# A change to a kernel

A Trainium2 kernel in Tile for eight cores. Each change is traced through the code before it is run; then its result is given, and at the end why.

## The inputs

From the reference program:

~~~python
kernel_name = 'mk_recurrent_d1_jaxref_r8_866521'
~~~

The reference program's inputs, by name, type and shape, before any split over the cores:

~~~text
L0_attn_x: bfloat16 [4, 1024, 128]
L0_attn_w_qkv: bfloat16 [384, 128]
L0_attn_b_qkv: bfloat16 [384]
L0_attn_w_lepe: bfloat16 [128, 1, 3]
L0_attn_b_lepe: bfloat16 [128]
L0_ffn_g_shared: bfloat16 [128]
L0_ffn_W1_s: bfloat16 [2, 128, 512]
L0_ffn_b1_s: bfloat16 [2, 512]
L0_ffn_W2_s: bfloat16 [2, 512, 128]
L0_ffn_b2_s: bfloat16 [2, 128]
L0_ffn_g_routed: bfloat16 [128]
L0_ffn_W1_r: bfloat16 [8, 128, 512]
L0_ffn_b1_r: bfloat16 [8, 512]
L0_ffn_W2_r: bfloat16 [8, 512, 128]
L0_ffn_b2_r: bfloat16 [8, 128]
L0_ffn_centroids: bfloat16 [128, 8]
~~~

## The kernel

This version passes the check below.

~~~python
import numpy as np
import ml_dtypes
from contextlib import ExitStack
from concourse import bass, mybir
AF = mybir.ActivationFunctionType
ALU = mybir.AluOpType
AX = mybir.AxisListType
F32 = mybir.dt.float32
BF16 = mybir.dt.bfloat16
I32 = mybir.dt.int32
C = 128
NK = 8
NQ = 4
NH = 16
NG = 4
NR = 8
CAP = 64
SHIFT = 75.0
CAP_MAX = CAP + 0.5
RS_MAX = 2.5e30
AVW = 5
def input_shard_spec():
    return {"L0_attn_x": (("core_a", "core_b"), None, None)}
def _tables():
    n = np.arange(1024, dtype=np.float32)[:, None]
    div = np.exp(np.arange(0, 8, 2, dtype=np.float32) * (-np.log(10000.0) / 8)).astype(np.float32)
    ang = (n * div).astype(np.float32)
    sin, cos = np.sin(ang), np.cos(ang)
    cs = np.repeat(cos, 2, axis=1)
    sn = np.repeat(sin, 2, axis=1)
    sn[:, 0::2] *= -1.0
    tok = np.arange(128)[:, None] * 4 + np.arange(4)[None, :]
    out = np.zeros((2, 128, 194), np.float32)
    ind = np.zeros((2, 3, 512), ml_dtypes.bfloat16)
    for h in range(2):
        order = np.concatenate([tok + 512 * h, tok + 512 * (1 - h)], axis=1)
        kc, ks = cs[order], sn[order]
        out[h, :, 0:64] = kc.reshape(128, 64)
        out[h, :, 64:128] = ks.reshape(128, 64)
        sc = np.float32(1.0 / np.sqrt(8.0))
        out[h, :, 128:160] = (kc[:, :4] * sc).reshape(128, 32)
        out[h, :, 160:192] = (ks[:, :4] * sc).reshape(128, 32)
        out[h, :, 192] = float(h == 1)
        out[h, :, 193] = float(h == 0)
        own = (tok + 512 * h).T.reshape(512)
        ind[h, 0] = own != 0
        ind[h, 1] = own != 1023
        ind[h, 2] = 1.0
    con = np.concatenate([np.eye(128), np.triu(np.ones((128, 128)), 1), np.tile(np.arange(1, CAP + 1), (128, 1))], axis=1)
    return out, ind, con.astype(ml_dtypes.bfloat16)
def kernel(tc, ins, outs):
    nc = tc.nc
    x = ins["L0_attn_x"]
    out = outs[0]
    tab_np, ind_np, con_np = _tables()
    tab_d = nc.inline_tensor(tab_np, name="rope_tab")
    ind_d = nc.inline_tensor(ind_np, name="lepe_ind")
    con_d = nc.inline_tensor(con_np, name="const_tab")
    def after(a, b):
        tc.add_manual_dep(a.ins, b.ins.name, mybir.DependencyInfo(mybir.DependencyClass.NoSync, mybir.DependencyReason.DATA), reason="order")
    def order(*insts):
        for a, b in zip(insts[1:], insts):
            after(a, b)
    pid = nc.sync.partition_id()
    half = pid % 2
    oth = 1 - half
    es = ExitStack()
    with es:
        P = es.enter_context(tc.sbuf_pool(name="const", bufs=1))
        W2 = es.enter_context(tc.sbuf_pool(name="work", bufs=2))
        PP = es.enter_context(tc.sbuf_pool(name="pp", bufs=6))
        PS = es.enter_context(tc.psum_pool(name="ps", bufs=3))
        PA = es.enter_context(tc.psum_pool(name="pa", bufs=1))
        def sbank(shape, dt, name):
            return PS.tile(shape, dt, name=name, tag="s")
        def abank(shape, dt, name):
            return PA.tile(shape, dt, name=name, tag="a")
        def mbank(shape, dt, name):
            return PA.tile(shape, dt, name=name, tag="m")
        x_sb = P.tile([128, NK, C], BF16, name="x_sb")
        xf = x[0, :, :]
        nc.sync.dma_start(out=x_sb[:, 0:4, :], in_=xf[bass.ds(half * 512, 512), :].rearrange("(p t) c -> p t c", t=4))
        nc.sync.dma_start(out=x_sb[:, 4:8, :], in_=xf[bass.ds(oth * 512, 512), :].rearrange("(p t) c -> p t c", t=4))
        con = P.tile([128, 256 + CAP], BF16, name="con")
        nc.scalar.dma_start(out=con[:], in_=con_d[:, :])
        ident, tri, iota = con[:, 0:128], con[:, 128:256], con[:, 256:256 + CAP]
        wq_sb = P.tile([128, 3, C], BF16, name="wq_sb")
        nc.scalar.dma_start(out=wq_sb[:], in_=ins["L0_attn_w_qkv"][:, :].rearrange("(s p) c -> p s c", p=128))
        brow = P.tile([128, 256], BF16, name="brow")
        nc.vector.memset(brow[:], 0.0)
        nc.scalar.dma_start(out=brow[0:1, :], in_=ins["L0_attn_b_qkv"][0:256].unsqueeze(0))
        cent = P.tile([128, 8], BF16, name="cent")
        nc.scalar.dma_start(out=cent[:], in_=ins["L0_ffn_centroids"][:, :])
        vrow = P.tile([42, C], BF16, name="vrow")
        nc.scalar.dma_start(out=vrow[0:8, :], in_=ins["L0_ffn_b1_s"][:, :].rearrange("e (k h) -> (e k) h", h=128))
        nc.scalar.dma_start(out=vrow[40:41, :], in_=ins["L0_ffn_g_shared"][:].unsqueeze(0))
        nc.sync.dma_start(out=vrow[41:42, :], in_=ins["L0_ffn_g_routed"][:].unsqueeze(0))
        nc.sync.dma_start(out=vrow[8:40, :], in_=ins["L0_ffn_b1_r"][:, :].rearrange("e (k h) -> (e k) h", h=128))
        w1 = P.tile([128, 10, 512], BF16, name="w1")
        w2 = P.tile([128, 10, 4, C], BF16, name="w2")
        nc.sync.dma_start(out=w1[:, 0:2, :], in_=ins["L0_ffn_W1_s"][:, :, :].rearrange("e c h -> c e h"))
        tab = P.tile([128, 194], F32, name="tab")
        nc.sync.dma_start(out=tab[:], in_=tab_d[bass.ds(half, 1), :, :].rearrange("o p f -> (o p) f"))
        nc.sync.dma_start(out=w1[:, 2:6, :], in_=ins["L0_ffn_W1_r"][0:4, :, :].rearrange("e c h -> c e h"))
        nc.sync.dma_start(out=w1[:, 6:10, :], in_=ins["L0_ffn_W1_r"][4:8, :, :].rearrange("e c h -> c e h"))
        lrow = P.tile([128, 5], BF16, name="lrow")
        nc.sync.dma_start(out=lrow[:, 0:3], in_=ins["L0_attn_w_lepe"][:, 0, :])
        nc.sync.dma_start(out=lrow[:, 3:4], in_=ins["L0_attn_b_lepe"][:].unsqueeze(1))
        nc.sync.dma_start(out=lrow[:, 4:5], in_=ins["L0_attn_b_qkv"][256:384].unsqueeze(1))
        nc.sync.dma_start(out=w2[:, 0:2, :, :], in_=ins["L0_ffn_W2_s"][:, :, :].rearrange("e (k h) c -> h e k c", h=128))
        nc.sync.dma_start(out=w2[:, 2:10, :, :], in_=ins["L0_ffn_W2_r"][:, :, :].rearrange("e (k h) c -> h e k c", h=128))
        b2 = P.tile([128, C], BF16, name="b2")
        nc.gpsimd.memset(b2[:], 0.0)
        nc.sync.dma_start(out=b2[0:8, :], in_=ins["L0_ffn_b2_r"][:, :])
        nc.sync.dma_start(out=b2[8:10, :], in_=ins["L0_ffn_b2_s"][:, :])
        indt = P.tile([128, 512], BF16, name="indt")
        nc.gpsimd.memset(indt[:], 0.0)
        nc.sync.dma_start(out=indt[0:3, :], in_=ind_d[bass.ds(half, 1), :, :].rearrange("o p f -> (o p) f"))
        nc.scalar.preload_act_table_set("natural_log_exp_and_others")
        ones0 = P.tile([128, 128], BF16, name="ones0")
        nc.vector.memset(ones0[:], 0.0)
        nc.vector.memset(ones0[0:1, :], 1.0)
        ones = P.tile([128, 128], BF16, name="ones")
        nc.vector.memset(ones[:], 1.0)
        kaug = [P.tile([128, NK, 4, 32], BF16, name=f"kaug{g}") for g in range(NG)]
        qaug = [P.tile([128, NQ, 4, 32], BF16, name=f"qaug{g}") for g in range(NG)]
        kT = [P.tile([128, NK, C], BF16, name=f"kT{g}") for g in range(NG)]
        qT = [P.tile([128, 4, 512], BF16, name=f"qT{g}") for g in range(NG)]
        sel = P.tile([128, NQ, NR, 128], BF16, name="sel")
        vaug = P.tile([128, NK, NH + AVW - 1, 9], BF16, name="vaug")
        gate = P.tile([128, NQ, 16], BF16, name="gate")
        gT = P.tile([128, NQ, C], BF16, name="gT")
        def zero(eng, ap):
            eng.memset(ap.bitcast(F32), 0.0)
        zero(nc.vector, sel[:].rearrange("p t e s -> p (t e s)"))
        zero(nc.vector, qT[0][:].rearrange("p h q -> p (h q)"))
        for g in range(NG):
            nc.gpsimd.memset(qaug[g][:, :, :, 24:32], 0.0)
            nc.gpsimd.memset(kaug[g][:, :, :, 24:32], 1.0)
        nc.gpsimd.memset(gate[:], 1.0)
        nc.gpsimd.memset(vaug[:, :, 0:NH, 8:9], 1.0)
        nc.gpsimd.memset(vaug[:, :, NH:, :], 0.0)
        nc.gpsimd.memset(gT[:], 0.0)
        xT_ps = abank([128, NQ, C], BF16, "xT_ps")
        for t in range(NQ):
            nc.tensor.transpose(xT_ps[:, t, :], x_sb[:, t, :], ident)
        xT = P.tile([128, NQ, C], BF16, name="xT")
        nc.scalar.copy(xT[:], xT_ps[:])
        wt_ps = mbank([128, 3, C], BF16, "wt_ps")
        for s in range(3):
            nc.tensor.transpose(wt_ps[:, s, :], wq_sb[:, s, :], ident)
        wT = P.tile([128, 384], BF16, name="wT")
        nc.scalar.copy(wT[:], wt_ps[:].rearrange("p s c -> p (s c)"))
        k_ps = sbank([128, NK, C], F32, "k_ps")
        q_ps = sbank([128, NQ, C], F32, "q_ps")
        for b in range(2):
            nc.tensor.matmul(k_ps[:, 4 * b:4 * b + 4, :], lhsT=ones0[:], rhs=brow[:, 128:256].unsqueeze(1).to_broadcast([128, 4, 128]), start=True, stop=False, skip_group_check=True)
        nc.tensor.matmul(q_ps[:], lhsT=ones0[:], rhs=brow[:, 0:128].unsqueeze(1).to_broadcast([128, 4, 128]), start=True, stop=False, skip_group_check=True)
        eps2 = float(np.finfo(np.float32).eps)
        st = P.tile([128, NK, 6], F32, name="st")
        sa = P.tile([128, 12], F32, name="sa")
        sd = P.tile([128, NK], F32, name="sd")
        sv = P.tile([128, NK], F32, name="sv")
        lnv = P.tile([128, 12], F32, name="lnv")
        r = P.tile([128, 12], F32, name="r")
        nb = P.tile([128, 12], F32, name="nb")
        xn = P.tile([128, NK, C], BF16, name="xn")
        xr = P.tile([128, NQ, C], BF16, name="xr")
        xnT = P.tile([128, NK, C], BF16, name="xnT")
        xrS = P.tile([128, NQ, C], BF16, name="xrS")
        for t in range(NK):
            nc.vector.bn_stats(out=st[:, t, :], in_=x_sb[:, t, :])
        nc.vector.tensor_tensor(out=sd[:], in0=st[:, :, 1], in1=st[:, :, 4], op=ALU.subtract)
        nc.vector.tensor_tensor(out=sv[:], in0=st[:, :, 2], in1=st[:, :, 5], op=ALU.add)
        nc.vector.scalar_tensor_tensor(out=sd[:], in0=sd[:], scalar=32.0, in1=sd[:], op0=ALU.mult, op1=ALU.mult)
        nc.vector.tensor_tensor(out=sa[:, 0:8], in0=st[:, :, 1], in1=st[:, :, 4], op=ALU.add)
        nc.vector.tensor_tensor(out=sv[:], in0=sd[:], in1=sv[:], op=ALU.add)
        nc.vector.tensor_scalar(out=lnv[:, 0:8], in0=sv[:], scalar1=1.0 / 128, scalar2=1e-5, op0=ALU.mult, op1=ALU.add)
        nc.vector.tensor_scalar(out=lnv[:, 8:12], in0=sv[:, 0:4], scalar1=(1.0 + eps2) / 128, scalar2=1e-5 * eps2, op0=ALU.mult, op1=ALU.add)
        nc.vector.tensor_copy(sa[:, 8:12], sa[:, 0:4])
        nc.scalar.activation(lnv[:], lnv[:], AF.Ln)
        nc.scalar.activation(r[:], lnv[:], AF.Exp, scale=-0.5)
        nb_i = nc.vector.scalar_tensor_tensor(out=nb[:], in0=sa[:], scalar=-0.5, in1=r[:], op0=ALU.mult, op1=ALU.mult)
        for t in range(NK):
            if t < 5:
                xn_i = nc.vector.tensor_scalar(out=xn[:, t, :], in0=x_sb[:, t, :], scalar1=r[:, t:t + 1], scalar2=nb[:, t:t + 1], op0=ALU.mult, op1=ALU.add)
            else:
                nc.scalar.activation(xn[:, t, :], x_sb[:, t, :], AF.Identity, bias=nb[:, t:t + 1], scale=r[:, t:t + 1])
        for t in range(NQ):
            xr_last = nc.gpsimd.tensor_scalar(out=xr[:, t, :], in0=x_sb[:, t, :], scalar1=r[:, 8 + t:9 + t], scalar2=nb[:, 8 + t:9 + t], op0=ALU.mult, op1=ALU.add)
        xt_ps = sbank([128, 2, NK, C], BF16, "xt_ps")
        for t in range(NK):
            nc.tensor.transpose(xt_ps[:, t // 4, t % 4, :], xn[:, t, :], ident)
        xnT_i = nc.vector.tensor_copy(xnT[:, 0:4, :], xt_ps[:, 0, 0:4, :])
        xnT_a = nc.scalar.copy(xnT[:, 4:8, :], xt_ps[:, 1, 0:4, :])
        k_mm = []
        for t in range(4):
            nc.tensor.matmul(q_ps[:, t, :], lhsT=xnT[:, t, :], rhs=wT[:, 0:128], start=False, stop=True, skip_group_check=True)
        for t in range(NK):
            k_mm.append(nc.tensor.matmul(k_ps[:, t, :], lhsT=xnT[:, t, :], rhs=wT[:, 128:256], start=False, stop=True, skip_group_check=True))
        phk = P.tile([128, NK, NH, 8], F32, name="phk")
        phq = P.tile([128, NQ, NH, 8], F32, name="phq")
        ek = P.tile([128, NK, C], F32, name="ek")
        eq = P.tile([128, NQ, C], F32, name="eq")
        exps = []
        exps.append(nc.scalar.activation(eq[:], q_ps[:], AF.Exp))
        exps.append(nc.scalar.activation(ek[:], k_ps[:], AF.Exp))
        vt_ps = mbank([128, 42], BF16, "vt_ps")
        nc.tensor.transpose(vt_ps[:], vrow[:], ident[0:42, 0:42])
        fcols = P.tile([128, 42], F32, name="fcols")
        fc_i = nc.vector.tensor_copy(fcols[:], vt_ps[:])
        lg = mbank([128, 5, 8], F32, "lg")
        for t in range(NQ):
            nc.tensor.matmul(lg[:, t, :], lhsT=xT[:, t, :], rhs=cent[:], start=True, stop=True)
        nc.tensor.matmul(lg[:, 4, :], lhsT=ones[:], rhs=cent[:], start=True, stop=True)
        lcs = P.tile([128, 8], F32, name="lcs")
        sg = P.tile([128, NQ, 8], F32, name="sg")
        m8 = P.tile([128, NQ, 8], F32, name="m8")
        ss = P.tile([128, NQ], F32, name="ss")
        lt = P.tile([128, NQ, 8], F32, name="lt")
        mask = P.tile([128, NQ, 8], BF16, name="mask")
        posm = P.tile([128, NQ, 8], BF16, name="posm")
        d = [nb_i, fc_i, xn_i]
        d.append(nc.vector.tensor_copy(lcs[:], lg[:, 4, :]))
        d.append(nc.vector.tensor_tensor(out=lt[:], in0=lcs[:].unsqueeze(1).to_broadcast([128, NQ, 8]), in1=nb[:, 0:4].unsqueeze(2).to_broadcast([128, NQ, 8]), op=ALU.mult))
        d.append(nc.vector.tensor_tensor(out=sg[:], in0=lg[:, 0:4, :], in1=r[:, 0:4].unsqueeze(2).to_broadcast([128, NQ, 8]), op=ALU.mult))
        d.append(nc.vector.tensor_tensor(out=sg[:], in0=sg[:], in1=lt[:], op=ALU.add))
        d.append(xnT_i)
        sg_i = nc.scalar.activation(sg[:], sg[:], AF.Exp, scale=-1.0)
        order(sg_i, xnT_a, *exps)
        d.append(nc.vector.tensor_scalar_add(sg[:], sg[:], 1.0))
        d.append(nc.vector.reciprocal(sg[:], sg[:]))
        for t in range(NQ):
            d.append(nc.vector.max(out=m8[:, t, :], in_=sg[:, t, :]))
        d.append(nc.vector.tensor_tensor(out=mask[:], in0=sg[:], in1=m8[:, :, 1:2].to_broadcast([128, NQ, 8]), op=ALU.is_ge))
        pos_ps = mbank([128, NQ, 8], F32, "pos_ps")
        pos_i = nc.tensor.matmul(pos_ps[:], lhsT=tri, rhs=mask[:], start=True, stop=True)
        after(k_mm[4], pos_i)
        d.append(nc.vector.tensor_reduce(out=ss[:], in_=sg[:], axis=AX.X, op=ALU.add))
        d.append(nc.vector.reciprocal(ss[:], ss[:]))
        d.append(nc.vector.scalar_tensor_tensor(out=posm[:], in0=pos_ps[:], scalar=1.0, in1=mask[:], op0=ALU.add, op1=ALU.mult))
        d.append(nc.vector.tensor_scalar_min(eq[:], eq[:], 1.0))
        d.append(nc.vector.scalar_tensor_tensor(out=phq[:].rearrange("p t h d -> p t (h d)"), in0=q_ps[:], scalar=1.0, in1=eq[:], op0=ALU.add, op1=ALU.max))
        def build_sel(o):
            return nc.vector.tensor_tensor(out=sel[:, o::2, :, CAP * o:CAP * o + CAP], in0=iota.unsqueeze(1).unsqueeze(1).to_broadcast([128, 2, NR, CAP]), in1=posm[:, o::2, :].unsqueeze(3).to_broadcast([128, 2, NR, CAP]), op=ALU.is_equal)
        d.append(build_sel(0))
        xr_ps = abank([128, NQ, C], BF16, "xr_ps")
        for t in range(NQ):
            nc.tensor.transpose(xr_ps[:, t, :], xr[:, t, :], ident)
        d.append(nc.vector.tensor_scalar(out=xrS[:], in0=xr_ps[:], scalar1=fcols[:, 40:41], scalar2=None, op0=ALU.mult))
        d.append(build_sel(1))
        hts = [P.tile([128, 4, 512], BF16, name=f"ht{e}") for e in range(2)]
        htr = [P.tile([128, 4, 4 * CAP], BF16, name=f"htr{e}") for e in range(NR)]
        gelus = []
        def up_shared(e, cp):
            hp = sbank([128, 2, 512], F32, "hp")
            for j in range(2):
                c = 2 * cp + j
                nc.tensor.matmul(hp[:, j, :], lhsT=w1[:, e, 128 * c:128 * c + 128], rhs=xrS[:].rearrange("p t c -> p (t c)"), start=True, stop=True)
            for j in range(2):
                c = 2 * cp + j
                i = nc.scalar.activation(hts[e][:, c, :], hp[:, j, :], AF.Gelu, bias=fcols[:, 4 * e + c:4 * e + c + 1])
                if not gelus:
                    for x_ in exps:
                        after(i, x_)
                gelus.append(i)
        for g in range(1, NG):
            zero(nc.gpsimd, qT[g][:].rearrange("p h q -> p (h q)"))
        es.enter_context(tc.manual_schedule(engines={mybir.EngineType.PE, mybir.EngineType.Activation}))
        d.append(nc.vector.tensor_tensor(out=sg[:], in0=sg[:], in1=mask[:], op=ALU.mult))
        d.append(nc.vector.tensor_tensor(out=gate[:, :, 0:8], in0=sg[:], in1=ss[:].unsqueeze(2).to_broadcast([128, NQ, 8]), op=ALU.mult))
        xg = P.tile([128, NQ, NR, CAP], BF16, name="xg")
        def gather(t):
            o = CAP * (t % 2)
            xg_ps = (abank if t >= 2 else mbank)([128, NR, CAP], F32, "xg_ps")
            nc.tensor.matmul(xg_ps[:], lhsT=xr[:, t, :], rhs=sel[:, t, :, o:o + CAP], start=True, stop=True)
            d.append(nc.vector.tensor_scalar(out=xg[:, t, :, :], in0=xg_ps[:], scalar1=fcols[:, 41:42], scalar2=None, op0=ALU.mult))
        up_shared(0, 0)
        up_shared(0, 1)
        gather(0)
        gather(2)
        up_shared(1, 0)
        gather(1)
        gather(3)
        up_shared(1, 1)
        d.append(nc.vector.tensor_scalar_min(ek[:], ek[:], 1.0))
        d.append(nc.vector.scalar_tensor_tensor(out=phk[:].rearrange("p t h d -> p t (h d)"), in0=k_ps[:], scalar=1.0, in1=ek[:], op0=ALU.add, op1=ALU.max))
        order(*d)
        for o in range(2):
            part = sel[:, o::2, :, CAP * o:CAP * o + CAP]
            nc.gpsimd.tensor_tensor(out=part, in0=part, in1=gate[:, o::2, 0:8].unsqueeze(3).to_broadcast([128, 2, NR, CAP]), op=ALU.mult)
        def up_routed(e):
            hp = sbank([128, 4, 4 * CAP], F32, "hr")
            for c in range(4):
                nc.tensor.matmul(hp[:, c, :], lhsT=w1[:, 2 + e, 128 * c:128 * c + 128], rhs=xg[:, :, e, :], start=True, stop=True)
            for c in range(4):
                j = 8 + 4 * e + c
                gelus.append(nc.scalar.activation(htr[e][:, c, :], hp[:, c, :], AF.Gelu, bias=fcols[:, j:j + 1]))
        def norms(ph, nt):
            sq = P.tile([128, nt, NH, 8], F32, name=f"sq{nt}")
            n2 = P.tile([128, nt, NH], F32, name=f"n2_{nt}")
            nc.gpsimd.tensor_tensor(out=sq[:], in0=ph[:], in1=ph[:], op=ALU.mult)
            nc.vector.tensor_reduce(out=n2[:], in_=sq[:], axis=AX.X, op=ALU.add)
            return n2
        nk = norms(phk, NK)
        nq = norms(phq, NQ)
        mkb = P.tile([128, NH], BF16, name="mkb")
        nc.vector.tensor_reduce(out=mkb[:], in_=nk[:].rearrange("p t h -> p h t"), axis=AX.X, op=ALU.max)
        def norm_a():
            mk_ps = mbank([16, 128], BF16, "mk_ps")
            nc.tensor.transpose(mk_ps[:], mkb[:], ident)
            mkx = P.tile([16, 1], F32, name="mkx")
            nc.vector.tensor_reduce(out=mkx[:], in_=mk_ps[:], axis=AX.X, op=ALU.max)
            nc.vector.tensor_scalar(out=mkd[:], in0=ident[0:16, 0:16], scalar1=mkx[:], scalar2=1.01 / 8, op0=ALU.mult, op1=ALU.mult)
        mkd = P.tile([16, 16], BF16, name="mkd")
        z = P.tile([128, NQ, NH], F32, name="z")
        y0 = P.tile([128, NQ, NH], F32, name="y0")
        yi = P.tile([128, NQ, NH], F32, name="yi")
        def norm_b():
            mb_ps = mbank([128, NH], F32, "mb_ps")
            nc.tensor.matmul(mb_ps[:], lhsT=ones[0:16, :], rhs=mkd[:], start=True, stop=True)
            nc.vector.tensor_tensor(out=z[:], in0=nq[:], in1=mb_ps[:].unsqueeze(1).to_broadcast([128, NQ, NH]), op=ALU.mult)
            nc.vector.tensor_scalar(out=y0[:].bitcast(I32), in0=z[:].bitcast(I32), scalar1=0.5, scalar2=float(0x1FBD1DF5), op0=ALU.mult, op1=ALU.add)
            nc.vector.reciprocal(yi[:], y0[:])
            nc.vector.tensor_tensor(out=yi[:], in0=yi[:], in1=z[:], op=ALU.mult)
            nc.vector.tensor_tensor(out=y0[:], in0=y0[:], in1=yi[:], op=ALU.add)
        def rope(ph, nt, tco, aug, is_q, g):
            src = ph[:, :, 4 * g:4 * g + 4, :]
            t1 = W2.tile([128, nt, 4, 8], F32, name=f"t1_{nt}")
            t2 = W2.tile([128, nt, 4, 8], F32, name=f"t2_{nt}")
            ct = tab[:, tco:tco + nt * 8].rearrange("p (t d) -> p t d", d=8).unsqueeze(2).to_broadcast([128, nt, 4, 8])
            so = tco + nt * 8
            stt = tab[:, so:so + nt * 8].rearrange("p (t d) -> p t d", d=8).unsqueeze(2).to_broadcast([128, nt, 4, 8])
            for par in range(2):
                i = nc.gpsimd.tensor_tensor(out=t2[:, :, :, par::2], in0=src[:, :, :, 1 - par::2], in1=stt[:, :, :, par::2], op=ALU.mult)
            nc.vector.tensor_tensor(out=t1[:], in0=src, in1=ct, op=ALU.mult)
            nc.vector.tensor_tensor(out=t1[:], in0=t1[:], in1=t2[:], op=ALU.add)
            ho = (0, 8) if is_q else (0, 16)
            lo = 16 if is_q else 8
            nc.vector.tensor_copy(aug[:, :, :, ho[0]:ho[0] + 8], t1[:])
            nc.vector.tensor_tensor(out=aug[:, :, :, lo:lo + 8], in0=t1[:], in1=aug[:, :, :, 0:8], op=ALU.subtract)
            return nc.gpsimd.tensor_copy(aug[:, :, :, ho[1]:ho[1] + 8], aug[:, :, :, 0:8])
        def dve_k(g):
            return rope(phk, NK, 0, kaug[g], False, g)
        def dve_q(g):
            return rope(phq, NQ, 128, qaug[g], True, g)
        def dve_m(g):
            nc.vector.tensor_scalar(out=qaug[g][:, :, :, 24], in0=y0[:, :, 4 * g:4 * g + 4], scalar1=-0.5, scalar2=SHIFT, op0=ALU.mult, op1=ALU.add)
        held = {}
        def bank_of(name, shape, dt, bank=mbank):
            if name not in held:
                held[name] = bank(shape, dt, name)
            return held[name]
        def pe_k(g, part, bank=mbank):
            ktp = bank_of(f"ktp{g}", [128, NK, C], BF16, bank)
            for t in range(4 * part, 4 * part + 4):
                nc.tensor.transpose(ktp[:, t, :], kaug[g][:, t, :, :].rearrange("p h d -> p (h d)"), ident)
            if part == 1:
                nc.vector.tensor_copy(kT[g][:], ktp[:])
        def pe_q(g, bank=mbank):
            qtp = bank_of(f"qtp{g}", [128, NQ, C], BF16, bank)
            for t in range(NQ):
                nc.tensor.transpose(qtp[:, t, :], qaug[g][:, t, :, :].rearrange("p h d -> p (h d)"), ident)
            for h in range(4):
                hs = slice(32 * h, 32 * h + 32)
                j = nc.vector.tensor_copy(qT[g][hs, h, :], qtp[hs, :, :].rearrange("p t c -> p (t c)"))
            return j
        selT = P.tile([128, NQ, NR, 128], BF16, name="selT")
        def sel_trans(t, b):
            stp = bank_of(f"stp{t}", [128, NR, 128], BF16)
            for e in range(4 * b, 4 * b + 4):
                nc.tensor.transpose(stp[:, e, :], sel[:, t, e, :], ident)
            if b == 1:
                nc.vector.tensor_copy(selT[:, t, :, :], stp[:])
        up_routed(0)
        up_routed(1)
        v_ps = sbank([128, NK, C], F32, "v_ps")
        for t in range(NK):
            nc.tensor.matmul(v_ps[:, t, :], lhsT=xnT[:, t, :], rhs=wT[:, 256:384], start=True, stop=True)
        dve_q(0)
        dve_k(0)
        up_routed(2)
        up_routed(3)
        norm_a()
        up_routed(4)
        pe_k(0, 0, abank)
        pe_k(0, 1, abank)
        norm_b()
        for g in range(NG):
            dve_m(g)
        for b in range(2):
            nc.vector.tensor_copy(vaug[:, 4 * b:4 * b + 4, 0:NH, 0:8], v_ps[:, 4 * b:4 * b + 4, :].rearrange("p t (h d) -> p t h d", d=8))
        up_routed(5)
        up_routed(6)
        dve_mark = pe_q(0)
        up_routed(7)
        dve_k(1)
        pool_mark = dve_q(1)
        for g in (2, 3):
            dve_k(g)
            dve_q(g)
        xh = P.tile([128, NQ, C], F32, name="xh")
        wl = P.tile([128, 3, C], BF16, name="wl")
        vecT = P.tile([128, C], BF16, name="vecT")
        lep = P.tile([128, NQ, C], F32, name="lep")
        facc = P.tile([128, NQ, C], F32, name="facc")
        sh3 = P.tile([128, 2, C], BF16, name="sh3")
        yg = P.tile([128, NR, 2, C], BF16, name="yg")
        def gates():
            gp = mbank([16, NQ, C], BF16, "gp")
            for t in range(NQ):
                nc.tensor.transpose(gp[:, t, :], gate[:, t, :], ident)
            nc.vector.tensor_copy(gT[0:16, :, :], gp[:])
            for t in range(NQ):
                i = nc.gpsimd.tensor_scalar(out=xh[:, t, :], in0=x_sb[:, t, :], scalar1=r[:, t:t + 1], scalar2=nb[:, t:t + 1], op0=ALU.mult, op1=ALU.add)
                after(i, pool_mark)
        def down(e, tp):
            y = bank_of(f"y{e // 2}", [128, 2, 2, C], F32)
            for c in range(4):
                nc.tensor.matmul(y[:, e % 2, tp, :], lhsT=htr[e][:, c, 128 * tp:128 * tp + 128], rhs=w2[:, 2 + e, c, :], start=(c == 0), stop=(c == 3))
            if e % 2 == 1 and tp == 1:
                nc.vector.tensor_copy(yg[:, e - 1:e + 1, :, :], y[:])
        def ffn_sum(t, part):
            fp = bank_of("fps", [128, NQ, C], F32)
            if part == 0:
                nc.tensor.matmul(fp[:, t, :], lhsT=gT[:, t, :], rhs=b2[:], start=True, stop=False)
            if part < 2:
                for c in range(4):
                    nc.tensor.matmul(fp[:, t, :], lhsT=hts[part][:, c, 128 * t:128 * t + 128], rhs=w2[:, part, c, :], start=False, stop=False)
            else:
                for e in range(4 * part - 8, 4 * part - 4):
                    nc.tensor.matmul(fp[:, t, :], lhsT=selT[:, t, e, :], rhs=yg[:, e, t // 2, :], start=False, stop=(e == NR - 1))
        def silu_a():
            nc.vector.tensor_tensor(out=facc[:], in0=held["fps"][:], in1=xh[:], op=ALU.add)
        def silu_b():
            sl = P.tile([128, NQ, C], F32, name="sl")
            nc.scalar.activation(sl[:], facc[:], AF.Tanh, scale=0.5)
            nc.vector.scalar_tensor_tensor(out=facc[:], in0=sl[:], scalar=1.0, in1=facc[:], op0=ALU.add, op1=ALU.mult)
            nc.vector.scalar_tensor_tensor(out=lep[:], in0=lep[:], scalar=0.5, in1=facc[:], op0=ALU.mult, op1=ALU.mult)
            nc.vector.tensor_tensor(out=lep[:], in0=lep[:], in1=x_sb[:, 0:4, :], op=ALU.add)
        wlf = P.tile([128, 5], F32, name="wlf")
        wv = P.tile([128, 3, C], BF16, name="wv")
        vec = P.tile([128, C], BF16, name="vec")
        def lepe_w():
            i = nc.vector.tensor_copy(wlf[:], lrow[:])
            after(i, dve_mark)
            bl, bv = wlf[:, 3:4], wlf[:, 4:5]
            for d in range(3):
                nc.vector.tensor_scalar(out=wv[:, d, :], in0=wq_sb[:, 2, :], scalar1=wlf[:, d:d + 1], scalar2=None, op0=ALU.mult)
            after(nc.gpsimd.memset(vec[:], 0.0), pool_mark)
            nc.vector.tensor_tensor(out=vec[:, 0:1], in0=bv, in1=wlf[:, 0:1], op=ALU.mult)
            nc.vector.tensor_tensor(out=vec[:, 1:2], in0=bv, in1=wlf[:, 2:3], op=ALU.mult)
            tmp = P.tile([128, 1], F32, name="ltmp")
            nc.vector.scalar_tensor_tensor(out=tmp[:], in0=wlf[:, 1:2], scalar=1.0, in1=bv, op0=ALU.add, op1=ALU.mult)
            nc.vector.tensor_tensor(out=vec[:, 2:3], in0=tmp[:], in1=bl, op=ALU.add)
            for i in (nc.gpsimd.tensor_copy(sh3[:, 0, 1:128], xnT[:, 3, 0:127]),
                      nc.gpsimd.tensor_copy(sh3[:, 1, 0:127], xnT[:, 0, 1:128]),
                      nc.gpsimd.tensor_tensor(out=sh3[:, 0, 0:1], in0=xnT[:, 7, 127:128], in1=tab[:, 192:193], op=ALU.mult),
                      nc.gpsimd.tensor_tensor(out=sh3[:, 1, 127:128], in0=xnT[:, 4, 0:1], in1=tab[:, 193:194], op=ALU.mult)):
                after(i, pool_mark)
        def lepe_t():
            lp = mbank([128, 4, C], BF16, "lp")
            for d in range(3):
                nc.tensor.transpose(lp[:, d, :], wv[:, d, :], ident)
            nc.tensor.transpose(lp[:, 3, :], vec[:], ident)
            nc.vector.tensor_copy(wl[:], lp[:, 0:3, :])
            nc.vector.tensor_copy(vecT[:], lp[:, 3, :])
        def lepe(t):
            lps = bank_of("lps", [128, NQ, C], F32)
            left = sh3[:, 0, :] if t == 0 else xnT[:, t - 1, :]
            right = sh3[:, 1, :] if t == 3 else xnT[:, t + 1, :]
            nc.tensor.matmul(lps[:, t, :], lhsT=left, rhs=wl[:, 0, :], start=True, stop=False)
            nc.tensor.matmul(lps[:, t, :], lhsT=xnT[:, t, :], rhs=wl[:, 1, :], start=False, stop=False)
            nc.tensor.matmul(lps[:, t, :], lhsT=right, rhs=wl[:, 2, :], start=False, stop=False)
            nc.tensor.matmul(lps[:, t, :], lhsT=indt[:, 128 * t:128 * t + 128], rhs=vecT[:], start=False, stop=True)
            if t == 3:
                nc.vector.tensor_copy(lep[:], lps[:])
        def part(f, *a):
            return lambda: f(*a)
        chunks = [part(pe_k, 1, 0), part(pe_k, 1, 1), None, part(pe_q, 1), None]
        chunks += [part(sel_trans, t, b) for t in range(2) for b in range(2)]
        chunks += [part(pe_k, 2, 0), part(pe_k, 2, 1), part(pe_q, 2)]
        chunks += [part(sel_trans, t, b) for t in range(2, 4) for b in range(2)]
        chunks += [part(pe_k, 3, 0), part(pe_k, 3, 1), part(pe_q, 3), gates]
        chunks += [part(down, e, tp) for e in range(NR) for tp in range(2)]
        chunks += [lepe_w, lepe_t] + [part(lepe, t) for t in range(NQ)]
        chunks += [part(ffn_sum, t, q) for t in range(NQ) for q in range(4)]
        chunks += [silu_a, None, silu_b]
        ov = out[:, :, :].rearrange("b s c -> (b s) c").rearrange("(r p t) c -> p r t c", r=8, t=4)
        unit = 0
        mines = [P.tile([128, 2 * C + 2], BF16, name=f"mine{ph}") for ph in range(2)]
        everys = [P.tile([128, 8, 2 * C + 2], BF16, name=f"every{ph}") for ph in range(2)]
        rss = P.tile([128, 2, NG, 2, 4], F32, name="rss")
        bad = P.tile([128, 4], F32, name="bad")
        atts = [P.tile([128, 2, NH, 8], F32, name=f"att{ph}") for ph in range(2)]
        def combine(ph, c0, c1):
            tl = slice(2 * ph, 2 * ph + 2)
            cs = slice(c0, c1)
            af = atts[ph][:].rearrange("p t h d -> p t (h d)")[:, :, cs]
            nc.vector.scalar_tensor_tensor(out=af, in0=af, scalar=0.5, in1=facc[:, tl, cs], op0=ALU.mult, op1=ALU.mult)
            nc.vector.tensor_tensor(out=mines[ph][:, 0:2 * C].rearrange("p (t c) -> p t c", c=C)[:, :, cs], in0=af, in1=lep[:, tl, cs], op=ALU.add)
        def send(ph):
            every = everys[ph]
            with tc.collective(replica_groups=[list(range(8))], shared_outs=[every[:]], sems=1) as cc:
                (recv,) = cc.sems
                cc.remote_dma_broadcast_einops(every[:], mines[ph][:], remote_sem=recv, repeat="R p f -> S p R f")
                cc.wait_inc(recv, 16, acquire=[every[:]])
            nc.sync.dma_start(out=ov[:, :, 2 * ph:2 * ph + 2, :], in_=every[:, :, 0:2 * C].rearrange("p r (t c) -> p r t c", c=C))
        def unsafe_sums(k):
            nc.vector.tensor_reduce(out=bad[:, k:k + 1], in_=rss[:].rearrange("p a g t h -> p (a g) (t h)")[:, 4 * k:4 * k + 4 , :], axis=AX.XY, op=ALU.max)
            nc.vector.tensor_scalar(out=bad[:, k:k + 1], in0=bad[:, k:k + 1], scalar1=RS_MAX, scalar2=None, op0=ALU.is_ge)
        ready = []
        units = [(ph, g, kc) for ph in range(2) for g in range(NG) for kc in range(NK)]
        sc, pr, avs = {}, {}, {}
        def qk(u):
            ph, g, kc = units[u]
            sc[u] = sbank([128, 4, 256], F32, "s")
            for h in (0, 2, 1, 3):
                hs = slice(64 * (h // 2), 64 * (h // 2) + 64)
                nc.tensor.matmul(sc[u][:, h, :], lhsT=kT[g][hs, kc, :], rhs=qT[g][hs, h, 256 * ph:256 * ph + 256], start=True, stop=True)
        def expo(u):
            pr[u] = PP.tile([128, 4, 256], BF16, name="p")
            i = nc.scalar.activation(pr[u][:], sc[u][:], AF.Exp)
            if u == 0 and not avs:
                for x_ in gelus:
                    after(i, x_)
        def rescale(u):
            ph, g, kc = units[u]
            av = avs[u // NK]
            rs = rss[:, ph, g, :, :]
            nc.vector.reciprocal(rs, av[:, :, :, 0, 8])
            nc.vector.tensor_tensor(out=atts[ph][:, :, 4 * g:4 * g + 4, :], in0=av[:, :, :, 0, 0:8], in1=rs.unsqueeze(3).to_broadcast([128, 2, 4, 8]), op=ALU.mult)
        def values(u, again=False):
            ph, g, kc = units[u]
            if kc == 0:
                avs[u // NK] = abank([128, 2, 4, AVW, 9], F32, "av")
            av = avs[u // NK]
            for h in range(4):
                for t in range(2):
                    nc.tensor.matmul(av[:, t, h, :, :], lhsT=pr[u][:, h, 128 * t:128 * t + 128], rhs=vaug[:, kc, 4 * g + h:4 * g + h + AVW, :], start=(kc == 0 and h == 0 and t == 0), stop=(kc == NK - 1), skip_group_check=True)
            if again:
                if kc == NK - 1:
                    rescale(u)
                return
            if u < len(chunks) and chunks[u]:
                chunks[u]()
            if u + 1 == len(chunks):
                combine(0, 0, C)
                nc.gpsimd.memset(mines[0][:, 2 * C:], 0.0)
                send(0)
                if ready:
                    combine(1, 0, 32 * len(ready))
            if kc == NK - 1:
                rescale(u)
                if ph == 1:
                    ready.append(g)
                    if u + 1 >= len(chunks):
                        combine(1, 32 * g, 32 * g + 32)
        qk(0)
        qk(1)
        for u in range(0, len(units), 2):
            expo(u)
            expo(u + 1)
            if u + 2 < len(units):
                qk(u + 2)
                qk(u + 3)
            values(u)
            values(u + 1)
            if u == 48:
                unsafe_sums(0)
                nc.vector.tensor_reduce(out=bad[:, 2:3], in_=posm[:].rearrange("p t e -> p (t e)"), axis=AX.X, op=ALU.max)
                nc.vector.tensor_scalar(out=bad[:, 2:3], in0=bad[:, 2:3], scalar1=CAP_MAX, scalar2=None, op0=ALU.is_gt)
                nc.vector.tensor_tensor(out=bad[:, 3:4], in0=bad[:, 0:1], in1=bad[:, 2:3], op=ALU.max)
        unsafe_sums(1)
        nc.vector.tensor_tensor(out=mines[1][:, 2 * C:], in0=bad[:, 1:2].to_broadcast([128, 2]), in1=bad[:, 3:4].to_broadcast([128, 2]), op=ALU.max)
        send(1)
        fl = P.tile([128, 1], BF16, name="fl")
        nc.vector.tensor_reduce(out=fl[:], in_=everys[1][:, :, 2 * C], axis=AX.X, op=ALU.max)
        fl_ps = mbank([1, 1], F32, "fl_ps")
        nc.tensor.matmul(fl_ps[:], lhsT=fl[:], rhs=ones[:, 0:1], start=True, stop=True)
        fli = P.tile([1, 1], I32, name="fli")
        nc.vector.tensor_copy(fli[:], fl_ps[:])
        redo = nc.values_load(fli[0:1, 0:1], min_val=0, max_val=128)
        with tc.If(redo > 0, preferred_fallthrough_block=False):
            held.clear()
            xrR = P.tile([128, NQ, C], BF16, name="xrR")
            xr2_ps = abank([128, NQ, C], BF16, "xr2_ps")
            for t in range(NQ):
                nc.tensor.transpose(xr2_ps[:, t, :], xr[:, t, :], ident)
            nc.vector.tensor_scalar(out=xrR[:], in0=xr2_ps[:], scalar1=fcols[:, 41:42], scalar2=None, op0=ALU.mult)
            f2 = mbank([128, NQ, C], F32, "fps2")
            for t in range(NQ):
                nc.tensor.matmul(f2[:, t, :], lhsT=gT[:, t, :], rhs=b2[:], start=True, stop=False)
                for e in range(2):
                    for c in range(4):
                        nc.tensor.matmul(f2[:, t, :], lhsT=hts[e][:, c, 128 * t:128 * t + 128], rhs=w2[:, e, c, :], start=False, stop=(e == 1 and c == 3))
            nc.vector.tensor_tensor(out=facc[:], in0=f2[:], in1=xh[:], op=ALU.add)
            for e in range(NR):
                hd = W2.tile([128, 4, 512], BF16, name="hd")
                for cp in range(2):
                    hp = sbank([128, 2, 512], F32, "hp")
                    for j in range(2):
                        c = 2 * cp + j
                        nc.tensor.matmul(hp[:, j, :], lhsT=w1[:, 2 + e, 128 * c:128 * c + 128], rhs=xrR[:].rearrange("p t c -> p (t c)"), start=True, stop=True)
                    for j in range(2):
                        c = 2 * cp + j
                        nc.scalar.activation(hd[:, c, :], hp[:, j, :], AF.Gelu, bias=fcols[:, 8 + 4 * e + c:9 + 4 * e + c])
                yd = mbank([128, NQ, C], F32, "yd")
                for t in range(NQ):
                    for c in range(4):
                        nc.tensor.matmul(yd[:, t, :], lhsT=hd[:, c, 128 * t:128 * t + 128], rhs=w2[:, 2 + e, c, :], start=(c == 0), stop=(c == 3))
                yw = W2.tile([128, NQ, C], F32, name="yw")
                nc.vector.tensor_tensor(out=yw[:], in0=yd[:], in1=gate[:, :, e:e + 1].to_broadcast([128, NQ, C]), op=ALU.mult)
                nc.vector.tensor_tensor(out=facc[:], in0=facc[:], in1=yw[:], op=ALU.add)
            for t in range(NQ):
                lepe(t)
            silu_b()
            mx = P.tile([128, NQ, NH], F32, name="mx")
            for g in range(NG):
                nc.vector.memset(qaug[g][:, :, :, 24:25], 0.0)
                pe_q(g)
                held.clear()
                for t in range(NQ):
                    for h in range(4):
                        hs = slice(64 * (h // 2), 64 * (h // 2) + 64)
                        sq_ps = sbank([128, 2, 512], F32, "sq_ps")
                        for b in range(2):
                            nc.tensor.matmul(sq_ps[:, b, :], lhsT=qT[g][hs, h, 128 * t:128 * t + 128], rhs=kT[g][hs, 4 * b:4 * b + 4, :], start=True, stop=True)
                        nc.vector.tensor_reduce(out=mx[:, t, 4 * g + h:4 * g + h + 1], in_=sq_ps[:], axis=AX.XY, op=ALU.max)
                nc.vector.tensor_scalar(out=qaug[g][:, :, :, 24], in0=mx[:, :, 4 * g:4 * g + 4], scalar1=-1.0, scalar2=None, op0=ALU.mult)
                pe_q(g)
                held.clear()
            for u in range(len(units)):
                qk(u)
                expo(u)
                values(u, True)
            for ph in range(2):
                combine(ph, 0, C)
            for ph in range(2):
                send(ph)
~~~

## The check

Each version is built for the chip and then run in the instruction-level simulator with its race detector on. The run must end, and the outputs must be finite and agree with the reference within bounds. A version can fail by a data race, a semaphore race, a deadlock, NaN or inf, wrong values, a read of memory that it has not written, or a refusal by the build. The simulator fills memory that was never written with NaN and refuses most reads of bytes that still belong to an earlier tile. Tile gives a tile its slot at its first write; tiles of one tag take their slots in the order in which the code first writes them, while other ready work may be reordered; a deadlock over slots is found when the kernel is built.

## Change 1, to the kernel above

~~~diff
--- before.py
+++ after.py
@@ -17,7 +17,7 @@
 CAP = 64
 SHIFT = 75.0
 CAP_MAX = CAP + 0.5
-RS_MAX = 2.5e30
+B_MAX = 72.0
 AVW = 5
 def input_shard_spec():
     return {"L0_attn_x": (("core_a", "core_b"), None, None)}
@@ -324,6 +324,12 @@
             nc.vector.reciprocal(yi[:], y0[:])
             nc.vector.tensor_tensor(out=yi[:], in0=yi[:], in1=z[:], op=ALU.mult)
             nc.vector.tensor_tensor(out=y0[:], in0=y0[:], in1=yi[:], op=ALU.add)
+        bad = P.tile([128, 2], F32, name="bad")
+        def checks():
+            nc.vector.tensor_reduce(out=bad[:, 0:1], in_=z[:].rearrange("p t h -> p (t h)"), axis=AX.X, op=ALU.max)
+            nc.vector.tensor_reduce(out=bad[:, 1:2], in_=posm[:].rearrange("p t e -> p (t e)"), axis=AX.X, op=ALU.max)
+            nc.vector.tensor_scalar(out=bad[:, 0:1], in0=bad[:, 0:1], scalar1=B_MAX * B_MAX, scalar2=None, op0=ALU.is_gt)
+            nc.vector.tensor_scalar(out=bad[:, 1:2], in0=bad[:, 1:2], scalar1=CAP_MAX, scalar2=bad[:, 0:1], op0=ALU.is_gt, op1=ALU.max)
         def rope(ph, nt, tco, aug, is_q, g):
             src = ph[:, :, 4 * g:4 * g + 4, :]
             t1 = W2.tile([128, nt, 4, 8], F32, name=f"t1_{nt}")
@@ -489,9 +495,8 @@
         ov = out[:, :, :].rearrange("b s c -> (b s) c").rearrange("(r p t) c -> p r t c", r=8, t=4)
         unit = 0
         mines = [P.tile([128, 2 * C + 2], BF16, name=f"mine{ph}") for ph in range(2)]
+        nc.gpsimd.memset(mines[1][:, 2 * C:], 0.0)
         everys = [P.tile([128, 8, 2 * C + 2], BF16, name=f"every{ph}") for ph in range(2)]
-        rss = P.tile([128, 2, NG, 2, 4], F32, name="rss")
-        bad = P.tile([128, 4], F32, name="bad")
         atts = [P.tile([128, 2, NH, 8], F32, name=f"att{ph}") for ph in range(2)]
         def combine(ph, c0, c1):
             tl = slice(2 * ph, 2 * ph + 2)
@@ -506,9 +511,6 @@
                 cc.remote_dma_broadcast_einops(every[:], mines[ph][:], remote_sem=recv, repeat="R p f -> S p R f")
                 cc.wait_inc(recv, 16, acquire=[every[:]])
             nc.sync.dma_start(out=ov[:, :, 2 * ph:2 * ph + 2, :], in_=every[:, :, 0:2 * C].rearrange("p r (t c) -> p r t c", c=C))
-        def unsafe_sums(k):
-            nc.vector.tensor_reduce(out=bad[:, k:k + 1], in_=rss[:].rearrange("p a g t h -> p (a g) (t h)")[:, 4 * k:4 * k + 4 , :], axis=AX.XY, op=ALU.max)
-            nc.vector.tensor_scalar(out=bad[:, k:k + 1], in0=bad[:, k:k + 1], scalar1=RS_MAX, scalar2=None, op0=ALU.is_ge)
         ready = []
         units = [(ph, g, kc) for ph in range(2) for g in range(NG) for kc in range(NK)]
         sc, pr, avs = {}, {}, {}
@@ -527,9 +529,9 @@
         def rescale(u):
             ph, g, kc = units[u]
             av = avs[u // NK]
-            rs = rss[:, ph, g, :, :]
-            nc.vector.reciprocal(rs, av[:, :, :, 0, 8])
-            nc.vector.tensor_tensor(out=atts[ph][:, :, 4 * g:4 * g + 4, :], in0=av[:, :, :, 0, 0:8], in1=rs.unsqueeze(3).to_broadcast([128, 2, 4, 8]), op=ALU.mult)
+            rs = W2.tile([128, 2, 4], F32, name="rs")
+            nc.vector.reciprocal(rs[:], av[:, :, :, 0, 8])
+            nc.vector.tensor_tensor(out=atts[ph][:, :, 4 * g:4 * g + 4, :], in0=av[:, :, :, 0, 0:8], in1=rs[:].unsqueeze(3).to_broadcast([128, 2, 4, 8]), op=ALU.mult)
         def values(u, again=False):
             ph, g, kc = units[u]
             if kc == 0:
@@ -546,7 +548,8 @@
                 chunks[u]()
             if u + 1 == len(chunks):
                 combine(0, 0, C)
-                nc.gpsimd.memset(mines[0][:, 2 * C:], 0.0)
+                checks()
+                nc.vector.tensor_copy(mines[0][:, 2 * C:], bad[:, 1:2].to_broadcast([128, 2]))
                 send(0)
                 if ready:
                     combine(1, 0, 32 * len(ready))
@@ -566,21 +569,14 @@
                 qk(u + 3)
             values(u)
             values(u + 1)
-            if u == 48:
-                unsafe_sums(0)
-                nc.vector.tensor_reduce(out=bad[:, 2:3], in_=posm[:].rearrange("p t e -> p (t e)"), axis=AX.X, op=ALU.max)
-                nc.vector.tensor_scalar(out=bad[:, 2:3], in0=bad[:, 2:3], scalar1=CAP_MAX, scalar2=None, op0=ALU.is_gt)
-                nc.vector.tensor_tensor(out=bad[:, 3:4], in0=bad[:, 0:1], in1=bad[:, 2:3], op=ALU.max)
-        unsafe_sums(1)
-        nc.vector.tensor_tensor(out=mines[1][:, 2 * C:], in0=bad[:, 1:2].to_broadcast([128, 2]), in1=bad[:, 3:4].to_broadcast([128, 2]), op=ALU.max)
-        send(1)
         fl = P.tile([128, 1], BF16, name="fl")
-        nc.vector.tensor_reduce(out=fl[:], in_=everys[1][:, :, 2 * C], axis=AX.X, op=ALU.max)
+        nc.vector.tensor_reduce(out=fl[:], in_=everys[0][:, :, 2 * C], axis=AX.X, op=ALU.max)
         fl_ps = mbank([1, 1], F32, "fl_ps")
         nc.tensor.matmul(fl_ps[:], lhsT=fl[:], rhs=ones[:, 0:1], start=True, stop=True)
         fli = P.tile([1, 1], I32, name="fli")
         nc.vector.tensor_copy(fli[:], fl_ps[:])
         redo = nc.values_load(fli[0:1, 0:1], min_val=0, max_val=128)
+        send(1)
         with tc.If(redo > 0, preferred_fallthrough_block=False):
             held.clear()
             xrR = P.tile([128, NQ, C], BF16, name="xrR")
~~~

### Trace

1. The hunks, in order.
 - Constant `RS_MAX` goes and `B_MAX = 72.0` arrives.
 - `bad` becomes [128, 2] F32 and moves up; `checks()` is defined, reading `z` and `posm`.
 - `mines[1][:, 2 * C:]` gets a GpSimd memset; `rss` and the old `bad` [128, 4] go.
 - `unsafe_sums` goes.
 - `rescale` uses a `W2` tile `rs` [128, 2, 4] F32, two slots.
 - At `u + 1 == len(chunks)`, `checks()` and a copy of `bad[:, 1:2]` replace the memset of `mines[0]`'s flag columns.
 - The `u == 48` block, the last `unsafe_sums(1)` and the flag write to `mines[1]` go; `fl` reads `everys[0]`; `send(1)` moves after `values_load`.

2. Names. `RS_MAX` and `unsafe_sums` were read only in removed lines. `rss` was read in `rescale` and `unsafe_sums`; the former now has `rs`. `bad` is defined outside `checks` before any call. `z` and `posm` are `P` tiles made earlier. No dangling name is left.

3. When does `send(0)` run? The chunk list counts 5 + 4 + 3 + 4 + 4 = 20, then 16 `down` makes 36, then 2 + 4 makes 42, then 16 `ffn_sum` makes 58, then `silu_a, None, silu_b` makes 61. So `u + 1 == len(chunks)` holds at u = 60, of 64 units. By then `ready` holds groups 0, 1 and 2 of phase 1 (u = 39, 47, 55), so `combine(1, 0, 96)` follows, and u = 63 adds `combine(1, 96, 128)`. All of `mines[1][:, 0:256]` is written before `send(1)`.

4. Are the inputs of `checks` written and unchanged at u = 60? `z` is written once, in `norm_b()`, called before the unit loop; its later lines only read it or its bit pattern into `y0`. `posm` is written once by the `scalar_tensor_tensor` on `pos_ps`. Neither tag is allocated again in `P`. Both reads are of live, written bytes.

5. Legality in `checks`. The first reduce flattens `z` to [128, 64] and writes F32 [128, 1]; the second flattens bf16 `posm` to [128, 32], the form used by the removed block. The third line has immediate `72.0 * 72.0 = 5184`. The fourth has an immediate `scalar1` and the pointer `scalar2=bad[:, 0:1]`. The Trainium skill's VectorE page allows a scalar to be an fp32 immediate or a [P, 1] operand; the same-dtype rule concerns two pointers, and here there is one, in F32. Everything starts at partition 0, so no quadrant differs. The output exactly equals `in0`, one element per partition, so no partial overlap arises.

6. Could the fourth line read `bad[:, 0:1]` stale? The Trainium skill's VectorE page warns that back-to-back DVE instructions do not make a [P, 1] scalar visible without a semaphore. Here the read-after-write is through a tracked tile and outside any critical section, so Tile emits the wait.

7. Flag bytes. `mines[0][:, 256:258]` gets bf16 0 or 1 from a broadcast [128, 2] copy, before `send(0)`. `mines[1][:, 256:258]` gets the memset 0.0. Is any byte of `mines[1]` unwritten when broadcast? Columns 0 to 255 come from `combine` and 256 to 257 from the memset, both tracked on the tile. The full 258 columns are covered, so no NaN crosses.

8. `fl` reads `everys[0][:, :, 256]`, [128, 8], bf16. It must follow the arrival; `cc.wait_inc(recv, 16, acquire=[every[:]])` in `send(0)` acquires that buffer. The output DMA from `everys[0]` is another reader, so no conflict. `fl_ps` sums at most 128 ones, which agrees with `max_val=128`.

9. Does moving `send(1)` behind `values_load` make a cycle between cores? The load needs `fli`, hence `fl_ps`, hence `everys[0]`, hence every peer's `send(0)`. No core's first `send(0)` needs a `send(1)` or the register `redo`: `mines[0]` comes from `combine(0, 0, C)` and `checks`. PE has manual order, and the `fl_ps` matmul stands after `values(63)`; none of those values wait on `everys`. Every core then reaches `send(1)`, which needs local `combine` results and its peers' `send(1)`. The chain runs one way.

10. Does each core take the same branch? `fl` takes the maximum over all eight senders' flags and the matmul sums over all partitions, so every core computes from the same broadcast data. Collectives inside the `If` are entered by all or none.

11. If redo runs, does a peer overwrite `everys[0]` while it is read? `send` declares `shared_outs=[every[:]]`, and the collective carries ready signals that its peers wait for. The lines of that mechanism are not printed; the redo's second use of both buffers already existed.

12. `rs` slots. Trips at u = 7, 15, 23 take slots 0, 1, 0; the third write follows the first tile's readers, the multiply in the same `rescale`. It is Vector to Vector with the tile released after that multiply, so no holder outlives its successor. Inside the `If` the same rotation continues. Space falls: `rss` was 256 bytes per partition, `rs` takes two small slots.

13. PSUM. `fl_ps` uses the single `m` slot; its predecessor is `fps`, read last by `silu_a` at u = 58. It is released well before, and the order of `m` tiles is unchanged.

14. Is the new test sound numerically? `mkd` scales by 1.01 / 8, so `z` bounds the squared score. `y0` after the step is about 2·sqrt(z), and `-0.5 * y0 + 75` shifts by B. With B at most 72 the smallest exponent is 75 − 144 = −69, about 1e-30, still a normal fp32; the largest is about 75, about 4e32, and 1024 such terms stay below fp32's limit. So an untriggered flag implies safe sums. A bound above 72 only makes redo run where the old test might not, and that path recomputes `facc`, `lep` (through `lepe`), the maxima and all units. The drawn input scale is not printed, so which path runs stays open.

15. Forecast. No fault was found on the printed lines. The riskiest new access is `fl` reading `everys[0]` ahead of `send(1)`; the line `cc.wait_inc(recv, 16, acquire=[every[:]])` in `send(0)` closes it. Residual doubt lies in the register load preceding a collective and in the redo path if the stricter bound trips it. The version should pass.

Verdict before the run: it passes the check (chance of passing: 86 in 100).

### Result

The version passed the check.

## Why change 1 passed

A near version read memory that it had not written, or went out of bounds:

~~~text
concourse.bass_interp.WorkerFailure: Worker process crashed during simulation: 3 (exit code 1)
Worker 3 raised RuntimeError: Attempt to read data for sbuf tensor mine1_592 (id: 115) accessed memory that's partially uninitialized
~~~

From that version to this one:

~~~diff
--- before.py
+++ after.py
@@ -496,4 +496,5 @@
         unit = 0
         mines = [P.tile([128, 2 * C + 2], BF16, name=f"mine{ph}") for ph in range(2)]
+        nc.gpsimd.memset(mines[1][:, 2 * C:], 0.0)
         everys = [P.tile([128, 8, 2 * C + 2], BF16, name=f"every{ph}") for ph in range(2)]
         atts = [P.tile([128, 2, NH, 8], F32, name=f"att{ph}") for ph in range(2)]
~~~

The place most easily broken is the flag pair `mines[1][:, 2 * C:]`. Change 1 removes its writer, the `tensor_tensor` with `out=mines[1][:, 2 * C:]`, since the flag now travels in `mines[0]`. Yet `send(1)` still broadcasts all of `mines[ph][:]`, 258 columns, while `combine` writes only 0 to 255. The line that fills 256 and 257 is `nc.gpsimd.memset(mines[1][:, 2 * C:], 0.0)`. The near version differs only by lacking it, and its message names `mine1_592` as "partially uninitialized". The rule is the checker's: the source of a broadcast such as this one must be wholly written before it is read. In the kernel before the change the removed `tensor_tensor` protected these bytes.

The early flag read holds too. `fl` reads `everys[0]`, which stands in `acquire=[every[:]]` of `send(0)`. `cc.wait_inc` by default executes nothing and holds no engine; it makes this core's later accesses of that buffer wait for 16, two from each of eight senders. So `fl`, and through `fl_ps` and `fli` the `values_load`, wait for every sender's flags, while no core's first `send(0)` depends on a `send(1)`.

On a chip the missing memset would send two stale columns that nobody reads: the output takes `0:2 * C` and `fl` reads `everys[0]` (not run).

The trace in hindsight. Step 7 decided it: columns 0 to 255 from `combine`, 256 and 257 from the memset. Step 8 closed the early flag read.

Step 14's bound holds: `z` is a query's squared norm times the largest squared key norm of its head times 1.01 / 8, so it bounds the squared score, and the 1.01 leaves room for the bf16 roundings of `mkb` and `mkd`. "`y0` after the step is about 2·sqrt(z)" and a shift of 75 − B are right, and the smallest exponent 75 − 144 = −69 gives about 1e-30, as said; the sums stand.

Step 11 rested on mechanism lines that are not printed; step 14 left open which path runs. The pass settles that the build accepts `values_load` ahead of `send(1)`; it does not show whether the redo ran.

To carry over. When a change moves a flag from one broadcast buffer to another, check that the old buffer's flag columns still get a writer if the send still covers the whole tile, and that the new read's buffer is in the `acquire=` of its own collective.
